# A change to a kernel

A Trainium2 kernel in raw Bass. Each change is traced through the code before it is run; then its result is given, and at the end why.

## The inputs

From the reference program:

~~~python
kernel_name = 'mk_seq_postln_d2_jaxref_r8_3eb1c5'
~~~

The reference program's inputs, by name, type and shape:

~~~text
L0_attn_x: float32 [16, 256, 128]
L0_attn_norm_scale: float32 [128]
L0_attn_wq: float32 [128, 16, 64]
L0_attn_wk: float32 [128, 16, 64]
L0_attn_wv: float32 [128, 16, 64]
L0_attn_w_out: float32 [16, 64, 128]
L0_attn_b_out: float32 [128]
L0_ffn_router_w: float32 [128, 8]
L0_ffn_router_b: float32 [8]
L0_ffn_sw1: float32 [128, 256]
L0_ffn_sb1: float32 [256]
L0_ffn_sw2: float32 [256, 128]
L0_ffn_sb2: float32 [128]
L0_ffn_rw1: float32 [8, 128, 256]
L0_ffn_rb1: float32 [8, 256]
L0_ffn_rw2: float32 [8, 256, 128]
L0_ffn_rb2: float32 [8, 128]
L1_attn_Wqkv: float32 [384, 128]
L1_attn_Wproj: float32 [128, 128]
L1_attn_bproj: float32 [128]
L1_ffn_router_w: float32 [8, 128]
L1_ffn_w1: float32 [8, 512, 128]
L1_ffn_w2: float32 [8, 128, 512]
~~~

## The kernel

This version passes the check below. Parts that the changes do not touch are left out, as marked.

~~~python
import concourse.bass as bass
from concourse import mybir
from contextlib import ExitStack
F32 = mybir.dt.float32
F32R = mybir.dt.float32r
ALU = mybir.AluOpType
ACT = mybir.ActivationFunctionType
AX = mybir.AxisListType
P = 128
ROWS, S, D = 16, 256, 128
NT = S // P
H, DH = 16, 64
HP = H // 2
E = 8
HID0, HID1 = 256, 512
M0, M1 = HID0 // P, HID1 // P
NH1, DH1 = 16, 8
SCALE = float(DH) ** -0.5
LN_EPS, RMS_EPS = 1e-5, 1e-6
SPLIT1 = 6
FIRST, LAST = 2, ROWS - 2
FILL_B = {(0, 1): ["D0p2"], (1, 0): ["WT0"], (1, 1): ["D0p3"], (2, 0): ["D0base"], (3, 0): ["X2T"], (3, 1): ["LQ0", "LQ1"]}
FILL_C = {(2, 1): ["D1e0"], (4, 1): ["D1e1"], (5, 1): ["D1e2"], (6, 1): ["D1e3"], (7, 0): ["D1e4"], (7, 1): ["D1e5"]}
def fill_units(it, s, place):
    b, c = 1 <= it <= ROWS, 2 <= it <= ROWS + 1
    return (FILL_B.get((s, place), []) if b else []) + (FILL_C.get((s, place), []) if c else [])
def pe_units(it):
# ... lines 28 to 30 left out
    turn = {"A": 0, "F": 0, "G": 1}
    def put(ring, *names, on=True):
        for name in names if on else ():
            banks = rings.get(ring, [ring])
            order.append((name, banks[turn.get(ring, 0) % len(banks)]))
            if ring in turn:
                turn[ring] += 1
# ... lines 38 to 71 left out
PRE = [("HT", "A0"), ("V0", "A1"), ("V1", "A0"), ("V2", "A1"), ("V3", "A0"), ("QK0", "A1"), ("QK1", "A0"), ("S0", "S0"), ("S1", "S1")]
BANKS = ["S0", "S1", "T0", "T1", "A0", "A1", "F0", "F1"]
def count_units(it):
    seen = {k: 0 for k in BANKS}
    for units in [PRE] + [pe_units(i) for i in range(it)]:
        for _, bank in units:
            seen[bank] += 1
    return seen
def number_units(units, seen):
    nth, per = {}, {k: 0 for k in BANKS}
    for name, bank in units:
        per[bank] += 1
        nth[name] = (bank, seen[bank] + per[bank])
    return nth, per
class Iteration:
    def __init__(self, it, step, banks):
        self.it, self.step, self.banks = it, step, banks
        self.a, self.b, self.c = it < ROWS, 1 <= it <= ROWS, 2 <= it <= ROWS + 1
        self.next = it < ROWS - 1
        self.nth, self.per = number_units(pe_units(it), count_units(it))
    def previous(self):
        if self.it == 0:
            return Before(self.banks)
        view = Iteration(self.it - 1, self.step, self.banks)
        view.per = self.per
        return view
    def at(self, lag, per, k):
        return (self.it - lag) * per + k + self.step * per
    def fill(self, name, before=0):
        bank, n = self.nth[name]
        return self.banks[bank][1], n - before + self.step * self.per[bank]
    def drain(self, name, before=0):
        bank, n = self.nth[name]
        return self.banks[bank][2], n - before + self.step * self.per[bank]
    def bank(self, name):
        return self.banks[self.nth[name][0]][0]
class Before(Iteration):
    def __init__(self, banks):
        self.it, self.step, self.banks = -1, 0, banks
        self.a = self.b = self.c = False
        self.next = True
        self.nth, self.per = number_units(PRE, {k: 0 for k in BANKS})
def transformer_blocks(nc, x_in, norm_scale, wq_in, wk_in, wv_in, wo_in, b_out_in,
# ... lines 115 to 117 left out
    with ctx:
        def sb(name, *shape):
            return ctx.enter_context(nc.sbuf_tensor(name, list(shape), F32))
        def split(name, *shape):
            return ctx.enter_context(nc.sbuf_tensor(name, list(shape), F32R))
        def sem(name):
            return ctx.enter_context(nc.semaphore(name))
# ... lines 125 to 141 left out
        down1 = sb("down1", P, E, M1, D)
        ident = sb("ident", P, P)
        table_load = sb("table_load", P, 1)
        minus_half, ln_eps, rms_eps, one_over_d = (sb(n, P, NT) for n in ("minus_half", "ln_eps", "rms_eps", "one_over_d"))
# ... lines 146 to 151 left out
        hT = split("hT_hi", P, S), split("hT_lo", P, S)
        values = sb("values", P, NT, H * DH)
        qk_hi, qk_lo = (split(n, P, 2, 2, S) for n in ("qk_hi", "qk_lo"))
        neg_max = sb("neg_max", P, H, NT)
        probs = sb("probs", P, 2, 2, NT, S)
        probsT = sb("probsT", P, 2, NT, S)
        row_sum = sb("row_sum", P, 2, 2 * NT)
        row_inv = sb("row_inv", P, 2, 2 * NT)
        oT = sb("oT", P, HP, S)
        x1 = sb("x1", P, NT, D)
        x1T = split("x1T_hi", P, S), split("x1T_lo", P, S)
        hid0 = sb("hid0", P, E + 1, M0, S)
        x2 = sb("x2", P, NT, D)
# ... lines 165 to 182 left out
        logits = [sb(f"logits{i}", P, NT, E) for i in range(2)]
        top8 = [sb(f"top8_{i}", P, NT, 8) for i in range(2)]
        top2 = [sb(f"top2_{i}", P, NT, 8) for i in range(2)]
        marked = [sb(f"marked{i}", P, NT, E) for i in range(2)]
        shifted = [sb(f"shifted{i}", P, NT, E) for i in range(2)]
        rexp = [sb(f"rexp{i}", P, NT, E) for i in range(2)]
        rsum = [sb(f"rsum{i}", P, NT) for i in range(2)]
        gates = [sb(f"gates{i}", P, NT, E + 1) for i in range(2)]
        stats = [sb(f"stats{i}", P, NT, 6) for i in range(4)]
        mv = [sb(f"mv{i}", P, NT, 2) for i in range(4)]
        var_eps = [sb(f"var_eps{i}", P, NT) for i in range(4)]
        std_inv = [sb(f"std_inv{i}", P, NT) for i in range(4)]
        banks = {}
        for n in BANKS:
            t = ctx.enter_context(nc.psum_tensor(f"bank_{n}", [P, 512], F32))
            banks[n] = (t, sem(f"filled_{n}"), sem(f"drained_{n}"))
        loaded = [sem(f"loaded{i}") for i in range(5)]
        consts_ready = sem("consts_ready")
        weights_rounded = sem("weights_rounded")
        weights_split = sem("weights_split")
        up_split = sem("up_split")
        qk_rounded = sem("qk_rounded")
        x_loaded = sem("x_loaded")
        sq_ready = sem("sq_ready")
        rms_ready = sem("rms_ready")
        h_ready = sem("h_ready")
        xplus_ready = sem("xplus_ready")
        probs_ready = sem("probs_ready")
        max_ready = sem("max_ready")
        stats_ready = [sem(f"stats_ready{i}") for i in range(4)]
        std_ready = [sem(f"std_ready{i}") for i in range(4)]
        ln_ready = [sem(f"ln_ready{i}") for i in range(4)]
        shifted_ready = [sem(f"shifted_ready{i}") for i in range(2)]
        rexp_ready = [sem(f"rexp_ready{i}") for i in range(2)]
        gates_ready = sem("gates_ready")
        x2plus_ready = sem("x2plus_ready")
        score_ready = sem("score_ready")
        exp1_ready = sem("exp1_ready")
        prod_ready = sem("prod_ready")
        pv1_ready = sem("pv1_ready")
        ao_ready = sem("ao_ready")
        stored = sem("stored")
        def run(eng, body, before=None):
            if before:
                before(Before(banks))
            for it in range(FIRST):
                body(Iteration(it, 0, banks))
            with eng.Fori(0, LAST - FIRST + 1) as step:
                body(Iteration(FIRST, step, banks))
            for it in range(LAST + 1, ROWS + 2):
                body(Iteration(it, 0, banks))
        def settled(eng, step):
            eng.drain()
        def half(i):
            return slice(i * NH1 // 2, (i + 1) * NH1 // 2)
        def head_pairs(t, hs):
            full = [P, hs.stop - hs.start, NH1, DH1]
            return (qkv1[:, t, hs, 0, :].rearrange("p h (a d) -> p h a d", a=1).broadcast_to(full),
                    qkv1[:, t, :, 1, :].rearrange("p (a g) d -> p a g d", a=1).broadcast_to(full))
        def weights_and_values(t, i):
            full = [P, NH1 // 2, DH1, NH1]
            return (score1[:, t, half(i)].rearrange("p h (a g) -> p h a g", a=1).broadcast_to(full),
                    qkv1[:, t, :, 2, :].rearrange("p g (a d) -> p a d g", a=1).broadcast_to(full))
        n_loads = [0] * 5
        def wait_weights(eng, v, group):
            first = {0: -1, 1: -1, 2: 0, 3: 1, 4: 1}[group]
            if v.it == first:
                eng.wait_ge(loaded[group], n_loads[group])
# ... lines 251 to 253 left out
            def load(group, dst, src):
                sp.dma_start(dst, src).then_inc(loaded[group], 16)
                n_loads[group] += 16
            def load_x(row):
                sp.dma_start(x_row[:], x_in[row, :, :].rearrange("(t p) d -> p t d", p=P)).then_inc(x_loaded, 16)
            def replicate(src, n):
                return bass.AP(src.tensor, src.offset, [[0, P], [1, n]])
# ... lines 261 to 283 left out
            def body(v):
                if v.next:
                    sp.wait_ge(h_ready, v.at(0, 1, 1))
                    sp.wait_ge(xplus_ready, v.at(0, 1, 1))
                    load_x(v.it + 1 + v.step)
                if v.c:
                    sp.wait_ge(ln_ready[3], v.at(2, 1, 1))
                    sp.dma_start(out[v.it - 2 + v.step, :, :].rearrange("(t p) d -> p t d", p=P), x4[:]).then_inc(stored, 16)
# ... lines 292 to 294 left out
        def _(pool):
            g = nc.gpsimd
            g.memset(ident[:], 0.0).then_inc(consts_ready, 1)
            pool.wait_ge(consts_ready, 1)
            g.affine_select(out=ident[:], in_=ident[:], compare_op=ALU.not_equal, fill=1.0, base=0,
# ... lines 300 to 309 left out
            def inverse_std(v, i, lag):
                pool.wait_ge(stats_ready[i], v.at(lag, 1, 1))
                settled(pool, g.tensor_tensor(var_eps[i][:], mv[i][:, :, 1], ln_eps[:], ALU.add))
                g.tensor_tensor(std_inv[i][:], var_eps[i][:], minus_half[:], ALU.pow).then_inc(std_ready[i], 1)
            def split_up_weights(group, *weights):
                pool.wait_ge(loaded[group], n_loads[group])
                for whole, (w_hi, _) in weights:
                    g.tensor_copy(w_hi[:], whole)
                pool.drain()
                for whole, (w_hi, w_lo) in weights:
                    ins = g.tensor_tensor(w_lo[:], whole, w_hi[:].bitcast(F32), ALU.subtract)
                ins.then_inc(up_split, 1)
            def rms(v):
                pool.wait_ge(sq_ready, v.at(-1, 1, 1))
                settled(pool, g.tensor_tensor(mean_sq[:], sum_sq[:], one_over_d[:], ALU.mult))
                settled(pool, g.tensor_tensor(mean_sq[:], mean_sq[:], rms_eps[:], ALU.add))
                g.tensor_tensor(rms_inv[:], mean_sq[:], minus_half[:], ALU.pow).then_inc(rms_ready, 1)
            def plus(v):
                wait_weights(pool, v, 1)
                pool.wait_ge(x_loaded, v.at(-1, 16, 16))
                if v.a:
                    pool.wait_ge(*v.drain("OUT"))
                g.tensor_tensor(x_plus[:], x_row[:], b_out[:, 0:1, :].broadcast_to([P, NT, D]), ALU.add).then_inc(xplus_ready, 1)
            def head_product(v):
                for t, i in ((0, 1), (1, 0), (1, 1))[0 if v.a else 1:]:
                    if (t, i) != (1, 1):
                        pool.wait_ge(*v.drain(f"LQ{t}"))
                    q, k = head_pairs(t, half(i))
                    settled(pool, g.tensor_tensor(prod[:, t, half(i)], q, k, ALU.mult))
                    ins = add_pairs(prod[:, t, half(i)], DH1)
                    if i == 1:
                        ins.then_inc(prod_ready, 1)
            def add_pairs(x, n):
                return g.tensor_tensor(x[:, :, :, 0:n // 2], x[:, :, :, 0:n // 2], x[:, :, :, n // 2:n], ALU.add)
            def value_product(v, t, halves=(0, 1)):
                pool.wait_ge(exp1_ready, v.at(1, NT, t + 1))
                for i in halves:
                    ins = g.tensor_tensor(pv1[:, t, half(i)], *weights_and_values(t, i), ALU.mult)
                    if t == 0:
                        pool.drain()
                    ins = add_pairs(pv1[:, t, half(i)], NH1) if t == 0 else ins
                    ins.then_inc(pv1_ready, 1)
            def body(v):
# ... lines 353 to 358 left out
                if v.b:
                    wait_weights(pool, v, 3)
                    inverse_std(v, 1, 1)
                    pool.wait_ge(ln_ready[1], v.at(1, 1, 1))
                    g.tensor_tensor(x3[:], x2[:], bproj[:, 0:1, :].broadcast_to([P, NT, D]), ALU.add).then_inc(x2plus_ready, 1)
                    head_product(v)
                    if v.a:
# ... lines 366 to 369 left out
                if v.b:
                    value_product(v, 1, (1,))
                if v.c:
                    inverse_std(v, 3, 2)
                if v.b:
                    inverse_std(v, 2, 1)
                if v.next:
                    plus(v)
            def before(v):
                rms(v)
                plus(v)
            run(pool, body, before)
        @block.scalar
        def _(act):
            sc = nc.scalar
            def squares_of(v):
                act.wait_ge(x_loaded, v.at(-1, 16, 16))
                for t in range(NT):
                    ins = sc.activation(h_row[:, t, :], x_row[:, t, :], ACT.Square, accum_out=sum_sq[:, t:t + 1])
                ins.then_inc(sq_ready, 1)
            def copy_out(v, name, dst, src):
                act.wait_ge(*v.fill(name))
                sc.activation(dst, src, ACT.Copy).then_inc(v.drain(name)[0], 1)
            def v_out(v, n):
                t, half = n // 2, n % 2
                copy_out(v, f"V{n}", values[:, t, half * 512:half * 512 + 512], v.bank(f"V{n}")[:, :])
            def o_out(v, s):
                copy_out(v, f"O{s}", oT[:, s, :], v.bank(f"O{s}")[:, 0:S])
            def qk_out(v, s):
                act.wait_ge(*v.fill(f"QK{s}"))
                sc.activation(qk_hi[:, s % 2], v.bank(f"QK{s}")[:, :].rearrange("p (a n) -> p a n", a=2), ACT.Copy).then_inc(qk_rounded, 1)
            def softmax_exp(v, h):
                unit = v.previous() if h < 2 else v
                act.wait_ge(max_ready, v.at(0, H, h + 1))
                for t in range(NT):
                    ins = sc.activation(probs[:, h // 2 % 2, h % 2, t, :], unit.bank(f"S{h}")[:, t * S:(t + 1) * S], ACT.Exp,
                                        bias=neg_max[:, h, t:t + 1],
                                        accum_out=row_sum[:, h // 2 % 2, h % 2 * NT + t:h % 2 * NT + t + 1])
                ins.then_inc(unit.drain(f"S{h}")[0], 1)
            def probsT_out(v, h):
                copy_out(v, f"T{h}", probsT[:, h % 2], v.bank(f"T{h}")[:, :].rearrange("p (k q) -> p k q", k=NT))
            def router_exp(v, i):
                lag = i + 1
                act.wait_ge(shifted_ready[i], v.at(lag, 1, 1))
                sc.activation(rexp[i][:], shifted[i][:], ACT.Exp).then_inc(rexp_ready[i], 1)
            def head_exp(v, t):
                act.wait_ge(score_ready, v.at(1, NT, t + 1))
                sc.activation(score1[:, t], score1[:, t], ACT.Exp, scale=1.0 / 8.0).then_inc(exp1_ready, 1)
            def gelu0(v, u):
                act.wait_ge(*v.fill(f"U0_{u}"))
                for m in range(M0):
                    ins = sc.activation(hid0[:, u, m, :], v.bank(f"U0_{u}")[:, m * S:(m + 1) * S], ACT.Gelu,
                                        bias=up0_b[:, u, m:m + 1])
                ins.then_inc(v.drain(f"U0_{u}")[0], 1)
            def gelu1(v, u):
                act.wait_ge(*v.fill(f"U1_{u}"))
                e, m = u // 2, u % 2 * 2
                sc.activation(hid1[:, e, m:m + 2, :], v.bank(f"U1_{u}")[:, :].rearrange("p (m n) -> p m n", m=2),
                              ACT.Gelu).then_inc(v.drain(f"U1_{u}")[0], 1)
            def transposed_probs(v, s):
                probsT_out(v, 2 * s)
                probsT_out(v, 2 * s + 1)
            def body(v):
# ... lines 433 to 438 left out
                if v.c:
                    router_exp(v, 1)
                for s in range(HP):
                    if v.a and s == HP - 2:
                        o_out(v, s - 1)
                        transposed_probs(v, s)
                    if v.a and s + 1 < HP:
                        softmax_exp(v, 2 * s + 2)
                    if v.b and s == 3:
                        copy_out(v, "X2T", x2T[:], v.bank("X2T")[:, 0:S])
                    if v.a and s + 1 < HP:
                        softmax_exp(v, 2 * s + 3)
                    if v.a and s >= 1 and s != HP - 2:
                        o_out(v, s - 1)
                    if v.b and s == 1:
                        copy_out(v, "WT0", gates0T, v.bank("WT0")[0:E + 1, 0:S])
                    if v.a and s != HP - 2:
                        transposed_probs(v, s)
                    if v.a and s + 3 < HP:
                        qk_out(v, s + 3)
                    if v.b and s == 3:
                        for t in range(NT):
                            copy_out(v, f"LQ{t}", qkv1[:, t].rearrange("p h c d -> p (h c d)"), v.bank(f"LQ{t}")[:, 0:3 * D])
                    if v.next and s == 1:
                        squares_of(v)
# ... lines 464 to 467 left out
                if v.a:
                    o_out(v, HP - 1)
                sc.activation(table_load[:], table_load[:], ACT.Gelu)
                if v.next:
                    for n in range(3):
                        v_out(v, n)
                if v.a:
                    for u in range(E + 1):
                        if v.b and u in (0, E // NT):
                            act.wait_ge(ao_ready, v.at(1, NT, u // (E // NT) + 1))
                        gelu0(v, u)
                if v.next:
                    v_out(v, 3)
                if v.b:
                    for u in range(2 * E):
                        gelu1(v, u)
            def before(v):
                squares_of(v)
                act.wait_ge(consts_ready, 2)
                for group, w, (w_hi, _), scale in zip((0, 1, 1), projections, (wv, wq, wk), (1.0, SCALE, 1.0)):
                    act.wait_ge(loaded[group], n_loads[group])
                    sc.activation(w_hi[:], w, ACT.Copy, scale=scale).then_inc(weights_rounded, 1)
                for n in range(4):
                    v_out(v, n)
            run(act, body, before)
        @block.vector
        def _(dve):
            ve = nc.vector
            dve.wait_ge(stored, 16)
            dve.wait_ge(consts_ready, 2)
            def head_max(v, h):
                dve.wait_ge(*v.fill(f"S{h}"))
                ve.tensor_reduce(neg_max[:, h, :], v.bank(f"S{h}")[:, :].rearrange("p (t k) -> p t k", t=NT),
                                 AX.X, ALU.max, negate=True).then_inc(max_ready, 1)
            def normalise(v, s):
                unit = v.previous() if s == 0 else v
                for j in range(2):
                    dve.wait_ge(*unit.drain(f"S{2 * s + j}"))
                settled(dve, ve.reciprocal(row_inv[:, s % 2, :], row_sum[:, s % 2, :]))
                for j in range(2):
                    for t in range(NT):
                        n = j * NT + t
                        ins = ve.tensor_scalar(probs[:, s % 2, j, t, :], probs[:, s % 2, j, t, :], row_inv[:, s % 2, n:n + 1],
                                               None, ALU.mult)
                    ins.then_inc(probs_ready, 1)
            def lower_qk(v, s):
                if s >= 2:
                    dve.wait_ge(qk_rounded, v.at(0, HP - 2, s - 1))
                ve.tensor_tensor(qk_lo[:, s % 2], v.bank(f"QK{s}")[:, :].rearrange("p (a n) -> p a n", a=2),
                                 qk_hi[:, s % 2].bitcast(F32), ALU.subtract).then_inc(v.drain(f"QK{s}")[0], 1)
            def split_weights(n):
                (w_hi, w_lo), scale = (wv, wq, wk)[n], (1.0, SCALE, 1.0)[n]
                dve.wait_ge(weights_rounded, n + 1)
                ve.scalar_tensor_tensor(w_lo[:], projections[n], scale, w_hi[:].bitcast(F32), ALU.mult, ALU.subtract).then_inc(weights_split, 1)
            def first_pair(v, s):
                dve.wait_ge(*v.fill(f"QK{s}"))
                settled(dve, ve.tensor_copy(qk_hi[:, s], v.bank(f"QK{s}")[:, :].rearrange("p (a n) -> p a n", a=2)))
                lower_qk(v, s)
            def ln_stats(v, i, y):
                for t in range(NT):
                    settled(dve, ve.bn_stats(stats[i][:, t, :], y[:, t, :]))
                for t in range(NT):
                    ins = ve.bn_aggr(mv[i][:, t, :], stats[i][:, t, :])
                ins.then_inc(stats_ready[i], 1)
            def ln_apply(v, i, x, lag):
                dve.wait_ge(std_ready[i], v.at(lag, 1, 1))
                for t in range(NT):
                    ins = ve.tensor_scalar(x[:, t, :], x[:, t, :], mv[i][:, t, 0:1], std_inv[i][:, t:t + 1],
                                           ALU.subtract, ALU.mult)
                ins.then_inc(ln_ready[i], 1)
            def route(v, i):
                for t in range(NT):
                    settled(dve, ve.max(top8[i][:, t, :], logits[i][:, t, :]))
                settled(dve, ve.tensor_copy(top2[i][:, :, 0:2], top8[i][:, :, 0:2]))
                for t in range(NT):
                    settled(dve, ve.match_replace(marked[i][:, t, :], top2[i][:, t, :], logits[i][:, t, :], -3.0e38))
                ve.tensor_tensor(shifted[i][:], logits[i][:], top8[i][:, :, 0:1].broadcast_to([P, NT, E]),
                                 ALU.subtract).then_inc(shifted_ready[i], 1)
                settled(dve, ve.tensor_tensor(marked[i][:], marked[i][:], logits[i][:], ALU.not_equal))
            def gate(v, i, lag):
                dve.wait_ge(rexp_ready[i], v.at(lag, 1, 1))
                settled(dve, ve.reduce_sum(rsum[i][:], rexp[i][:], AX.X))
                settled(dve, ve.reciprocal(rsum[i][:], rsum[i][:]))
                settled(dve, ve.tensor_tensor(marked[i][:], marked[i][:], rexp[i][:], ALU.mult))
                ins = ve.tensor_tensor(gates[i][:, :, 0:E], marked[i][:], rsum[i][:].rearrange("p (t a) -> p t a", a=1).broadcast_to([P, NT, E]),
                                       ALU.mult)
                if i == 0:
                    ins.then_inc(gates_ready, 1)
                settled(dve, ins)
            def mix(v, name, i, experts, acc, first, drain=True):
                dve.wait_ge(*v.fill(name))
                y = v.bank(name)[:, 0:len(experts) * NT * D].rearrange("p (j t d) -> p j t d", j=len(experts), t=NT)
                for j, e in enumerate(experts):
                    src = first if e == 0 else acc
                    for t in range(NT):
                        ins = ve.scalar_tensor_tensor(acc[:, t, :], y[:, j, t, :], gates[i][:, t, e:e + 1], src[:, t, :],
                                                      ALU.mult, ALU.add)
                    if e == experts[-1]:
                        ins.then_inc(v.drain(name)[0], 1)
                    if e != experts[-1] or drain:
                        settled(dve, ins)
            def head_product(v):
                dve.wait_ge(*v.drain("LQ0"))
                for i in range(1 if v.a else 2):
                    q, k = head_pairs(0, half(i))
                    ins = ve.tensor_tensor(prod[:, 0, half(i)], q, k, ALU.mult)
                    if i == 1:
                        ins.then_inc(prod_ready, 1)
                    settled(dve, ins)
            def value_product(v):
                for i in range(2):
                    ins = ve.tensor_tensor(pv1[:, 0, half(i)], *weights_and_values(0, i), ALU.mult)
                    ins.then_inc(pv1_ready, 1)
                    settled(dve, ins)
            def head_sum(v, t, i):
                if (t, i) != (0, 0):
                    dve.wait_ge(prod_ready, v.at(1, NT, t + 1))
                own = t == 0 and (i == 0 or not v.a)
                n = DH1 if own else DH1 // 2
                settled(dve, ve.reduce_sum(score1[:, t, half(i)], prod[:, t, half(i), :, 0:n], AX.X))
            def head_shift(v, t):
                settled(dve, ve.reduce_max(max1[:], score1[:, t], AX.X))
                ve.tensor_tensor(score1[:, t], score1[:, t], max1[:].rearrange("p (h a) -> p h a", a=1).broadcast_to([P, NH1, NH1]),
                                 ALU.subtract).then_inc(score_ready, 1)
            def head_softmax_sum(v, t):
                dve.wait_ge(exp1_ready, v.at(1, NT, t + 1))
                settled(dve, ve.reduce_sum(sum1[:, t], score1[:, t], AX.X))
                settled(dve, ve.reciprocal(inv1[:, t], sum1[:, t]))
            def head_mix(v, t, i):
                dve.wait_ge(pv1_ready, v.at(1, 2 * NT, 2 * t + i + 1))
                n = NH1 // 2 if v.a and t == 0 else NH1
                settled(dve, ve.reduce_sum(ao[:, t, half(i)], pv1[:, t, half(i), :, 0:n], AX.X))
            def head_divide(v, t):
                ve.tensor_tensor(ao[:, t], ao[:, t], inv1[:, t].rearrange("p (h a) -> p h a", a=1).broadcast_to([P, NH1, DH1]),
                                 ALU.mult).then_inc(ao_ready, 1)
            def input_norm(v):
                dve.wait_ge(rms_ready, v.at(-1, 1, 1))
                dve.wait_ge(x_loaded, v.at(-1, 16, 16))
                for t in range(NT):
                    ins = ve.tensor_scalar(h_row[:, t, :], x_row[:, t, :], rms_inv[:, t:t + 1], None, ALU.mult)
                ins.then_inc(h_ready, 1)
            def input_transposed(v):
                dve.wait_ge(*v.fill("HT"))
                settled(dve, ve.tensor_scalar(hT[0][:], v.bank("HT")[:, 0:S], nscale[:, 0:1], None, ALU.mult))
                ve.scalar_tensor_tensor(hT[1][:], v.bank("HT")[:, 0:S], nscale[:, 0:1], hT[0][:].bitcast(F32),
                                        ALU.mult, ALU.subtract).then_inc(v.drain("HT")[0], 1)
            def residual(v, name, y, x):
                dve.wait_ge(*v.fill(name))
                ve.tensor_tensor(y[:], v.bank(name)[:, 0:NT * D].rearrange("p (t d) -> p t d", t=NT),
                                 x[:], ALU.add).then_inc(v.drain(name)[0], 1)
                dve.drain()
            def transposed_out(v, name, xT=None, halves=None):
                dve.wait_ge(*v.fill(name))
                source = v.bank(name)[:, 0:S]
                if halves:
                    ins = ve.tensor_copy(halves[0][:], source)
                if xT:
                    ins = ve.tensor_copy(xT[:], source)
                if halves:
                    settled(dve, ins)
                    ins = ve.tensor_tensor(halves[1][:], source, halves[0][:].bitcast(F32), ALU.subtract)
                ins.then_inc(v.drain(name)[0], 1)
            def fill_out(v, s, place):
                for name in fill_units(v.it, s, place):
                    if name[:3] == "D0p":
                        p = int(name[3:])
                        mix(v, name, 0, (2 * p, 2 * p + 1), x2, x1, not v.a or p == 3)
                    if name == "D0base":
                        residual(v, name, x2, x2)
                        ln_stats(v, 1, x2)
                    if name[:3] == "D1e":
                        mix(v, name, 1, (int(name[3:]),), x4, x3, not v.a or s >= HP - 2)
            def body(v):
                if v.b:
                    gate(v, 0, 1)
                    mix(v, "D0p0", 0, (0, 1), x2, x1, not v.a)
                if v.a:
                    normalise(v, 0)
                for s in range(HP):
                    if v.b and s == 3:
                        ln_apply(v, 1, x2, 1)
                    if v.a and s + 1 < HP:
                        head_max(v, 2 * s + 2)
                        head_max(v, 2 * s + 3)
                    if v.a and s + 2 < HP:
                        lower_qk(v, s + 2)
                    if v.b and s == 0:
                        mix(v, "D0p1", 0, (2, 3), x2, x1, not v.a)
                    if s not in (0, 3, HP - 1):
                        fill_out(v, s - 1, 1)
                    fill_out(v, s, 0)
                    if v.a and s + 1 < HP:
                        normalise(v, s + 1)
                    if v.c and s == 1:
                        gate(v, 1, 2)
                        dve.wait_ge(stored, v.at(2, 16, 16))
                    if s in (2, HP - 2):
                        fill_out(v, s, 1)
                    if v.next and s == 3:
                        input_norm(v)
                    if v.next and s == HP - 2:
                        input_transposed(v)
                    if v.b and s == 4:
                        head_product(v)
                    if v.b and s in (5, 6):
                        head_sum(v, s - 5, 0)
                        head_sum(v, s - 5, 1)
                        head_shift(v, s - 5)
                if v.b:
                    head_softmax_sum(v, 0)
                    if not v.a:
                        value_product(v)
                fill_out(v, HP - 1, 1)
                if v.b:
                    head_mix(v, 0, 0)
                if v.a:
                    dve.wait_ge(xplus_ready, v.at(0, 1, 1))
                    residual(v, "OUT", x1, x_plus)
                    ln_stats(v, 0, x1)
                if v.b:
                    head_mix(v, 0, 1)
                    head_divide(v, 0)
                if v.c:
                    mix(v, "D1e6", 1, (6,), x4, x3)
                if v.a:
                    ln_apply(v, 0, x1, 0)
                if v.b:
                    head_softmax_sum(v, 1)
                if v.a:
                    transposed_out(v, "X1T", halves=x1T)
                if v.c:
                    mix(v, "D1e7", 1, (7,), x4, x3)
                if v.b:
                    head_mix(v, 1, 0)
                    head_mix(v, 1, 1)
                    head_divide(v, 1)
                if v.b:
                    transposed_out(v, "AOT", aoT)
                if v.c:
                    ln_stats(v, 3, x4)
                if v.b:
                    dve.wait_ge(x2plus_ready, v.at(1, 1, 1))
                    residual(v, "PROJ", x3, x3)
                    ln_stats(v, 2, x3)
                if v.a:
                    dve.wait_ge(*v.fill("R0"))
                    ve.tensor_tensor(logits[0][:], v.bank("R0")[:, 0:NT * E].rearrange("p (t e) -> p t e", t=NT),
                                     router0_b[:, 0:1, :].broadcast_to([P, NT, E]), ALU.add).then_inc(v.drain("R0")[0], 1)
                    dve.drain()
                if v.c:
                    ln_apply(v, 3, x4, 2)
# ... lines 719 to 725 left out
                if v.b:
                    dve.wait_ge(*v.fill("R1"))
                    ve.tensor_copy(logits[1][:], v.bank("R1")[:, 0:NT * E].rearrange("p (t e) -> p t e", t=NT)).then_inc(v.drain("R1")[0], 1)
                    dve.drain()
                    route(v, 1)
                if v.next:
# ... lines 732 to 734 left out
            def before(v):
                input_norm(v)
                split_weights(0)
                input_transposed(v)
                split_weights(1)
                split_weights(2)
                first_pair(v, 0)
                first_pair(v, 1)
                head_max(v, 0)
                head_max(v, 1)
            run(dve, body, before)
        @block.tensor
        def _(pe):
            te = nc.tensor
            pe.wait_ge(consts_ready, 2)
            def tokens(t):
                return slice(t * P, (t + 1) * P)
            def transpose_row(bank, src):
                for t in range(NT):
                    ins = te.transpose(bank[0:src.shape[2], tokens(t)], src[:, t, :], ident[:])
                return ins
            def wait_drained(v, name, source):
                if v.nth[source][0] != v.nth[name][0]:
                    pe.wait_ge(*v.drain(source))
            def parts(pair, columns):
                return pair[0][:, columns], pair[1][:, columns]
            def products(out, stationary, moving):
                (s_hi, s_lo), (m_hi, m_lo) = stationary, moving
                te.matmul(out, s_lo, m_hi, start=True, stop=False)
                te.matmul(out, s_hi, m_lo, start=False, stop=False)
                return te.matmul(out, s_hi, m_hi, start=False, stop=True)
            def unit(v, name):
                bank = v.bank(name)
                if name[0] == "V":
                    n = int(name[1:])
                    if n == 0:
                        if v.it < 0:
                            pe.wait_ge(weights_split, 1)
                        wait_drained(v, name, "HT")
                    t, half = tokens(n // 2), slice(n % 2 * 512, n % 2 * 512 + 512)
                    return products(bank[:, :], parts(hT, t), parts(wv, half))
                if name[:2] == "QK":
                    s = int(name[2:])
                    if s == 0:
                        if v.it < 0:
                            pe.wait_ge(weights_split, 3)
                    for n, w in enumerate((wq, wk)):
                        ins = products(bank[:, n * S:(n + 1) * S], parts(w, tokens(s)), parts(hT, slice(0, S)))
                    return ins
                if name[0] == "S":
                    h = int(name[1:])
                    s, r = h // 2, slice(h % 2 * DH, h % 2 * DH + DH)
                    if s == 1:
                        pe.wait_ge(*v.previous().drain("QK1"))
                    else:
                        wait_drained(v, name, f"QK{s}")
                    for t in range(NT):
                        ins = products(bank[:, t * S:(t + 1) * S], (qk_hi[r, s % 2, 0, tokens(t)], qk_lo[r, s % 2, 0, tokens(t)]),
                                       (qk_hi[r, s % 2, 1, :], qk_lo[r, s % 2, 1, :]))
                    return ins
                if name[0] == "T":
                    h = int(name[1:])
                    pe.wait_ge(probs_ready, v.at(0, H, h + 1))
                    for k in range(NT):
                        for t in range(NT):
                            ins = te.transpose(bank[:, k * S + t * P:k * S + (t + 1) * P], probs[:, h // 2 % 2, h % 2, t, tokens(k)], ident[:])
                    return ins
                if name == "OUT":
                    wait_weights(pe, v, 2)
                if name == "D0p0":
                    wait_weights(pe, v, 3)
                if name == "X3T":
                    wait_weights(pe, v, 4)
                if name == "OUT":
                    for t in range(NT):
                        for s in range(HP):
                            if t == 0 and s == HP - 1:
                                wait_drained(v, name, f"O{s}")
                            ins = te.matmul(bank[:, tokens(t)], oT[:, s, tokens(t)], wo[:, s, :], start=s == 0, stop=s == HP - 1)
                    return ins
                if name[0] == "O":
                    s = int(name[1:])
                    for j in range(2):
                        pe.wait_ge(*v.drain(f"T{2 * s + j}"))
                    for k in range(NT):
                        for j in range(2):
                            r = slice(j * DH, j * DH + DH)
                            ins = te.matmul(bank[r, 0:S], values[:, k, s * P + j * DH:s * P + j * DH + DH],
                                            probsT[:, j, k, :], start=k == 0, stop=k == NT - 1)
                    return ins
                if name == "X1T":
                    pe.wait_ge(ln_ready[0], v.at(0, 1, 1))
                    return transpose_row(bank, x1)
                if name == "X2T":
                    pe.wait_ge(ln_ready[1], v.at(1, 1, 1))
                    return transpose_row(bank, x2)
                if name == "X3T":
                    pe.wait_ge(ln_ready[2], v.at(1, 1, 1))
                    return transpose_row(bank, x3)
                if name == "HT":
                    pe.wait_ge(h_ready, v.at(-1, 1, 1))
                    return transpose_row(bank, h_row)
                if name in ("R0", "R1"):
                    for t in range(NT):
                        out = bank[:, t * E:(t + 1) * E]
                        if name == "R0":
                            ins = products(out, parts(x1T, tokens(t)), parts(router0, slice(0, E)))
                        else:
                            ins = te.matmul(out, x3T[:, tokens(t)], router1[:], start=True, stop=True)
                    return ins
                if name == "WT0":
                    pe.wait_ge(gates_ready, v.at(1, 1, 1))
                    return transpose_row(bank, gates[0])
                if name[:3] == "U0_":
                    e = int(name[3:])
                    if e == 0:
                        wait_drained(v, name, "X1T")
                        if v.it == 0:
                            pe.wait_ge(up_split, 1)
                    for m in range(M0):
                        ins = products(bank[:, m * S:(m + 1) * S], (up0[0][:, e, tokens(m)], up0[1][:, e, tokens(m)]), parts(x1T, slice(0, S)))
                    return ins
                if name[:3] == "U1_":
                    u = int(name[3:])
                    if u == 0:
                        wait_drained(v, name, "X3T")
                        if v.it == 1:
                            pe.wait_ge(up_split, 2)
                    for m in range(2):
                        out, columns = bank[:, m * S:(m + 1) * S], tokens(u % 2 * 2 + m)
                        if u // 2 < SPLIT1:
                            ins = products(out, (up1[0][:, u // 2, columns], up1[1][:, u // 2, columns]), parts(x3T_parts, slice(0, S)))
                        else:
                            ins = te.matmul(out, up1_whole[:, u // 2 - SPLIT1, columns], x3T[:], start=True, stop=True)
                    return ins
                if name == "D0base":
                    wait_drained(v, name, "WT0")
                    for t in range(NT):
                        for k in range(M0):
                            te.matmul(bank[:, tokens(t)], hid0[:, E, k, tokens(t)], down0[:, E, k, :], start=k == 0, stop=False)
                        ins = te.matmul(bank[:, tokens(t)], gates0T[:, tokens(t)], down0_b[:], start=False, stop=True)
                    return ins
                if name[:3] in ("D0p", "D1e"):
                    hid, down, m, n = ((hid0, down0, M0, 2), (hid1, down1, M1, 1))[int(name[1])]
                    for j in range(n):
                        e = n * int(name[3:]) + j
                        for t in range(NT):
                            for k in range(m):
                                ins = te.matmul(bank[:, (j * NT + t) * P:(j * NT + t + 1) * P], hid[:, e, k, tokens(t)],
                                                down[:, e, k, :], start=k == 0, stop=k == m - 1)
                    return ins
# ... lines 886 to 889 left out
                if name == "AOT":
                    pe.wait_ge(ao_ready, v.at(1, NT, NT))
                    return transpose_row(bank, ao[:].rearrange("p t h d -> p t (h d)"))
                assert name == "PROJ"
# ... lines 894 to 897 left out
            def body(v):
                for name, bank in (pe_units(v.it) if v.it >= 0 else PRE):
                    free, count = v.drain(name, before=1)
                    if v.it > 0 or count:
                        pe.wait_ge(free, count)
                    unit(v, name).then_inc(v.fill(name)[0], 1)
            run(pe, body, body)
def kernel(**inputs):
# ... lines 906 to 924 left out
    args = [nc.dram_tensor(k, v.shape, mb.dt.from_np(v.dtype), kind="ExternalInput").ap() for k, v in arrays.items()]
    out = nc.dram_tensor("out", (16, 256, 128), mb.dt.from_np(np.dtype("float32")), kind="ExternalOutput").ap()
# ... lines 927 to 930 left out
~~~

## The check

Each version is built for the chip and then run in the instruction-level simulator with its race detector on. The run must end, and the outputs must be finite and agree with the reference within bounds. A version can fail by a data race, a semaphore race, a deadlock, NaN or inf, wrong values, a read of memory that it has not written, or a refusal by the build. The simulator fills memory that was never written with NaN and refuses most reads of bytes that still belong to an earlier tile.

## Change 1, to the kernel above

~~~diff
--- before.py
+++ after.py
@@ -207,7 +207,8 @@
         rms_ready = sem("rms_ready")
         h_ready = sem("h_ready")
         xplus_ready = sem("xplus_ready")
-        probs_ready = sem("probs_ready")
+        inverse_ready = sem("inverse_ready")
+        o_copied = sem("o_copied")
         max_ready = sem("max_ready")
         stats_ready = [sem(f"stats_ready{i}") for i in range(4)]
         std_ready = [sem(f"std_ready{i}") for i in range(4)]
@@ -394,7 +395,8 @@
                 t, half = n // 2, n % 2
                 copy_out(v, f"V{n}", values[:, t, half * 512:half * 512 + 512], v.bank(f"V{n}")[:, :])
             def o_out(v, s):
-                copy_out(v, f"O{s}", oT[:, s, :], v.bank(f"O{s}")[:, 0:S])
+                act.wait_ge(*v.fill(f"O{s}"))
+                sc.activation(oT[:, s, :], v.bank(f"O{s}")[:, 0:S], ACT.Copy).then_inc(o_copied, 1)
             def qk_out(v, s):
                 act.wait_ge(*v.fill(f"QK{s}"))
                 sc.activation(qk_hi[:, s % 2], v.bank(f"QK{s}")[:, :].rearrange("p (a n) -> p a n", a=2), ACT.Copy).then_inc(qk_rounded, 1)
@@ -499,17 +501,14 @@
                 dve.wait_ge(*v.fill(f"S{h}"))
                 ve.tensor_reduce(neg_max[:, h, :], v.bank(f"S{h}")[:, :].rearrange("p (t k) -> p t k", t=NT),
                                  AX.X, ALU.max, negate=True).then_inc(max_ready, 1)
-            def normalise(v, s):
+            def inverse_sums(v, s):
                 unit = v.previous() if s == 0 else v
                 for j in range(2):
                     dve.wait_ge(*unit.drain(f"S{2 * s + j}"))
-                settled(dve, ve.reciprocal(row_inv[:, s % 2, :], row_sum[:, s % 2, :]))
-                for j in range(2):
-                    for t in range(NT):
-                        n = j * NT + t
-                        ins = ve.tensor_scalar(probs[:, s % 2, j, t, :], probs[:, s % 2, j, t, :], row_inv[:, s % 2, n:n + 1],
-                                               None, ALU.mult)
-                    ins.then_inc(probs_ready, 1)
+                ve.reciprocal(row_inv[:, s % 2, :], row_sum[:, s % 2, :]).then_inc(inverse_ready, 1)
+            def o_scale(v, s):
+                dve.wait_ge(o_copied, v.at(0, HP, s + 1))
+                ve.tensor_tensor(oT[:, s, :], oT[:, s, :], v.bank(f"O{s}")[:, S:2 * S], ALU.mult).then_inc(v.drain(f"O{s}")[0], 1)
             def lower_qk(v, s):
                 if s >= 2:
                     dve.wait_ge(qk_rounded, v.at(0, HP - 2, s - 1))
@@ -642,7 +641,7 @@
                     gate(v, 0, 1)
                     mix(v, "D0p0", 0, (0, 1), x2, x1, not v.a)
                 if v.a:
-                    normalise(v, 0)
+                    inverse_sums(v, 0)
                 for s in range(HP):
                     if v.b and s == 3:
                         ln_apply(v, 1, x2, 1)
@@ -651,13 +650,15 @@
                         head_max(v, 2 * s + 3)
                     if v.a and s + 2 < HP:
                         lower_qk(v, s + 2)
+                    if v.a and s >= 1:
+                        o_scale(v, s - 1)
                     if v.b and s == 0:
                         mix(v, "D0p1", 0, (2, 3), x2, x1, not v.a)
                     if s not in (0, 3, HP - 1):
                         fill_out(v, s - 1, 1)
                     fill_out(v, s, 0)
                     if v.a and s + 1 < HP:
-                        normalise(v, s + 1)
+                        inverse_sums(v, s + 1)
                     if v.c and s == 1:
                         gate(v, 1, 2)
                         dve.wait_ge(stored, v.at(2, 16, 16))
@@ -681,6 +682,7 @@
                 if v.b:
                     head_mix(v, 0, 0)
                 if v.a:
+                    o_scale(v, HP - 1)
                     dve.wait_ge(xplus_ready, v.at(0, 1, 1))
                     residual(v, "OUT", x1, x_plus)
                     ln_stats(v, 0, x1)
@@ -794,7 +796,7 @@
                     return ins
                 if name[0] == "T":
                     h = int(name[1:])
-                    pe.wait_ge(probs_ready, v.at(0, H, h + 1))
+                    pe.wait_ge(*(v.previous() if h < 2 else v).drain(f"S{h}"))
                     for k in range(NT):
                         for t in range(NT):
                             ins = te.transpose(bank[:, k * S + t * P:k * S + (t + 1) * P], probs[:, h // 2 % 2, h % 2, t, tokens(k)], ident[:])
@@ -814,6 +816,12 @@
                     return ins
                 if name[0] == "O":
                     s = int(name[1:])
+                    pe.wait_ge(inverse_ready, v.at(0, HP, s + 1))
+                    for t in range(NT):
+                        for j in range(2):
+                            n = j * NT + t
+                            te.matmul(bank[j * DH:j * DH + DH, S + t * P:S + (t + 1) * P],
+                                      row_inv[:, s % 2, n:n + 1].broadcast_to([P, DH]), ident[:], start=True, stop=True)
                     for j in range(2):
                         pe.wait_ge(*v.drain(f"T{2 * s + j}"))
                     for k in range(NT):
~~~

### Trace

1. Hunks in order.
- Semaphores: `probs_ready` goes; `inverse_ready` and `o_copied` come.
- `o_out`: ACT copies columns 0:S of bank O{s} to `oT[:, s, :]` and increments `o_copied` instead of the bank's drained semaphore.
- `normalise` becomes `inverse_sums` (`row_inv` only, no `probs` scaling, no drain) and `o_scale` (`oT` times bank columns S:2S, then the drain increment).
- DVE body: `inverse_sums(0)`; `o_scale(s-1)` in loops 1 to 7 after `lower_qk`; `inverse_sums(s+1)` at the old place.
- After the loop: `o_scale(7)` before `residual(v, "OUT", ...)`.
- PE unit T: waits on the drain of S{h}.
- PE unit O: waits on `inverse_ready`, then four matmuls into columns S:2S.
The order inside `pe_units` is left out, as are parts of the ACT and DVE bodies.

2. Arithmetic of the broadcast. The matmul gives `lhsT.T @ rhs`. With `row_inv[:, s % 2, n:n + 1].broadcast_to([P, DH])` as lhsT, every one of the 64 output partitions holds sum over p of row_inv[p]·ident[p,q] = row_inv[q]. For t=0,1 the columns are 256:384 and 384:512; for j=0,1 the partitions are 0:64 and 64:128. `n = j * NT + t` agrees with the exp's `h % 2 * NT + t`. `oT` has head j on the same 64 partitions and query tokens along columns, so the product divides each query's output by its own sum. Deferring the division past a linear product is exact apart from rounding. Exps are at most 1 after the max subtraction, so nothing overflows and each sum is at least about 1.

3. PSUM flags. Do the later `start=k == 0` matmuls harm columns 256:512? The Trainium skill's PSUM page says `first_mm` clears bits over the bank and written quadrants, not the data. The four broadcasts are single complete groups, issued first, so they need no further accumulation. For the real product, j=0 writes quadrants 0 and 1, and j=1 writes 2 and 3; the j=1 start leaves j=0's bits set for k=1. The bank is 512 fp32 wide, and 2·S = 512 fits.

4. Operands. The output at partition 64 with 64 columns is the form the product already takes. The stationary step of 0 is a free-dimension step; dim 0 still steps one row. `o_scale` has one PSUM input and one SBUF input, with output to SBUF in fp32, all from partition 0: legal on VectorE. In and out are the same elements of `oT`, so there is no shifted overlap.

5. Are T's inputs ready? `softmax_exp` increments `unit.drain(f"S{h}")` on the second exp, with `unit = v.previous() if h < 2 else v`; T waits on that same expression. For it=0, h=0 that is `Before`, S0, count 1. For the looped trip, `previous` takes `view.per = self.per`, so the step term matches. The raw `probs` has no other writer now, and PE reads what ACT has finished.

6. Does ACT overwrite `probs` while T reads? exp(2s+4) writes half s%2, last read by T{2s}. ACT itself waited for T{2s}'s fill in `probsT_out` in loop s, earlier than exp(2s+4) in loop s+1. Across iterations, T12 and T13 are copied before the next heads 0 and 1. Closed.

7. Does `row_sum` change under the reciprocal? The reciprocal for s waits for both S drains. The next writer is exp(2s+4), which waits for `max_ready` from head_max(2s+4), later on DVE's FIFO than the reciprocal. The dropped drain leaves no DVE reader of `row_inv`; PE reads it behind `inverse_ready`, whose increment is on the reciprocal itself.

8. Does the reciprocal for s+2 overwrite `row_inv` while O{s} reads it? `inverse_sums(2)` runs at the end of loop 1; `o_scale(0)` in loop 1 waits for `o_copied` ≥ 1, whose ACT copy waited for O0's fill, so the PE reads are complete. Middle: `inverse_sums(6)` in loop 5 follows `o_scale(4)`. Last: `inverse_sums(7)` in loop 6 follows `o_scale(5)`. The next iteration's 0 and 1 follow `o_scale(7)`. Closed in each case.

9. Counts. Both new semaphores rise 8 per iteration: `v.at(0, HP, s + 1)` gives 1..8 for it=0, 17..24 for it=2, plus 8 per step. One increment per O unit still reaches the bank's drained semaphore, now from DVE. Other units in that bank may be drained by ACT, but PE fills the next only after the previous drain, so increments of two engines cannot exchange places.

10. Bank conflict. `o_scale` reads after `o_copied`, so ACT has left the bank; PE is kept out until the drain that `o_scale` makes.

11. `oT` into OUT. O7 is covered by `wait_drained(v, name, f"O{s}")` or by the bank's own wait. What covers O6? Formerly the T15 drain also implied ACT's copy of O6; now DVE finishes it, so that chain no longer suffices. In a ring of two banks, the units O7 and OUT following O6 must reuse O6's bank, and `pe.wait_ge(free, count)` then waits for O6's drain. O0 to O5 precede it on DVE. This depends on OUT being in the same ring as O, in unprinted `pe_units`; the conditional in `wait_drained` allows for a shared bank. The next iteration's ACT write of `oT[:, 0]` waits for the O0 fill, behind OUT on PE.

12. Deadlock. In loop s, `o_scale(s-1)` needs ACT's `o_out(s-1)`, which comes after exps 2s+2 and 2s+3 (before them at s=6). Their maxima come earlier in the same DVE loop. O{s-1} needs `inverse_ready` s, made in loop s-2, and T drains from ACT loop s-1. If its bank predecessor is O{s-2}, DVE freed it in loop s-1; if it is a QK, `lower_qk` precedes `o_scale`. At s=7, HT is drained in loop 6 by `input_transposed`; two-bank rotation puts HT behind O4 or O5, both scaled by then.

13. Could a filler ahead of O{s-1} on PE need a drain that DVE makes only after `o_scale(s-1)`? D0p2 is drained in loop 1 after `o_scale(0)`; D0p3, its possible follower, has place (1,1), late in step 1. D1e4 follows D1e2, drained in loop 6 before `o_scale(6)`; D1e5 follows D1e3, likewise. The printed lines show no cycle; the precise PE order is left out.

14. End of iteration. `o_scale(7)` comes after `head_mix(v, 0, 0)`, which waits for Pool's `pv1_ready`; that hangs on exp1, not on V banks or OUT. ACT can wait for V0 while DVE frees O7's bank. No circle appears.

15. Weighing: arithmetic, flags, counts and buffer reuse close. The riskiest new access is PE's read of `oT[:, 6]` in OUT, closed by the ring wait `pe.wait_ge(free, count)` if OUT rotates with O; next is the filler order in step 13. No printed line leads to a failure, so a pass is forecast.

Verdict before the run: it passes the check (chance of passing: 80 in 100).

### Result

The version failed with a data race.

~~~text
RaceCondition: Single-core race (core 0)
READ(x2) without proper synchronization with prior op WRITE(x2) which is DVE instruction #83, but this READ is only synchronized with DVE instructions through #82.
Prior Instruction I-1479 : DVE TensorScalarPtr out=[dt.float32@x2_set:[[256, 128], [1, 128]]] in=[dt.float32@bank_F0_set+256:[[512, 128], [1, 128]], dt.float32@gates0_set+1:[[18, 128], [1, 1]], dt.float32@x2_set:[[256, 128], [1, 128]]] op0=AluOpType.mult reverse0=False op1=AluOpType.add reverse1=False apply_transpose=False is_tensor_scalar_addr=False is_scalar_tensor_tensor=True is_tensor_tensor_scan=False negate_second_output=False 
Current Instruction I-1491 : DVE TensorScalarPtr wait:S[filled_F1]>=4 out=[dt.float32@x2_set:[[256, 128], [1, 128]]] in=[dt.float32@bank_F1_set:[[512, 128], [1, 128]], dt.float32@gates0_set+2:[[18, 128], [1, 1]], dt.float32@x2_set:[[256, 128], [1, 128]]] op0=AluOpType.mult reverse0=False op1=AluOpType.add reverse1=False apply_transpose=False is_tensor_scalar_addr=False is_scalar_tensor_tensor=True is_tensor_tensor_scan=False negate_second_output=False 
~~~

## Trying a fix

The read of `x2` in I-1491 is the first `D0p1` instruction (`bank_F1`, `gates0_set+2`, expert 2). The write in I-1479, DVE #83, is expert 1, t=0 of `D0p0` (`bank_F0_set+256`, `gates0_set+1`); the reader is covered only through #82. `mix(v, "D0p0", ..., not v.a)` leaves out its closing drain when `v.a` holds. `settled` around the reciprocal in `normalise(v, 0)` supplied one before `D0p1`. `inverse_sums` issues that reciprocal bare, so no drain separates the two mixes. The same loss affects the accumulation of `x4` by the `D1e` fillers. A repair can drain DVE between successive mixes. Putting `settled` back in `inverse_sums` does this at every old place, while draining inside one mix would mend only that pair.

~~~diff
--- before.py
+++ after.py
@@ -506,5 +506,5 @@
                 for j in range(2):
                     dve.wait_ge(*unit.drain(f"S{2 * s + j}"))
-                ve.reciprocal(row_inv[:, s % 2, :], row_sum[:, s % 2, :]).then_inc(inverse_ready, 1)
+                settled(dve, ve.reciprocal(row_inv[:, s % 2, :], row_sum[:, s % 2, :]).then_inc(inverse_ready, 1))
             def o_scale(v, s):
                 dve.wait_ge(o_copied, v.at(0, HP, s + 1))
~~~

The reciprocal is issued with its increment, then DVE drains, so each undrained `mix` has finished before the next one reads `x2` or `x4`. `inverse_sums(1)` and `inverse_sums(2)` stand between `D0p1`, `D0p2` and `D0p3`; later calls separate the `D1e` mixes. No count or buffer changes, and the drain waits only for earlier DVE work. What remains is the order in unprinted `pe_units`: a filler placed before an O unit, or OUT outside O's ring, could still expose a second fault. Chance of passing: 80 in 100.

The patched version passed the check.

The run confirms that the drain in `inverse_sums` clears the reported race and that no second fault shows in the simulator; the patched version was not run on a chip. It cures the fault. For `x4` only `D1e2` to `D1e3` had lost its drain: `head_product` and `head_sum` drain between the earlier `D1e` mixes. Between `D0p2` and `D0p3`, `gate(v, 1, 2)` drains once `v.c` holds.

## Why change 1 failed

The deciding rule comes from the message: a DVE read of a buffer that DVE wrote needs synchronization, and queue order alone is not counted. Before the change, the drain after the reciprocal in `normalise` protected `x2` as well.

On a chip, the Trainium skill's VectorE page measured that one intervening DVE op already removes stale same-engine reads. Several stand here, so likely only the checker objects; this pair was not run on a chip.

The trace in hindsight. Step 7 fell short. Its sentence "The dropped drain leaves no DVE reader of `row_inv`" is true of `row_inv`, but the step took the removed drain to serve only the reciprocal's own result. On DVE, `eng.drain()` settles all earlier DVE work, not only the reciprocal, and the printed `if e != experts[-1] or drain` shows that some accumulations skip their own closing drain. Walking DVE from `D0p0` to `D0p1` at it=1 would have shown the gap.

Step 15 is therefore false where it says "No printed line leads to a failure": the printed DVE body shows the two mixes with no drain between them.

To carry over. When a change removes a drain, list at least every earlier undrained write on that engine and its next same-engine reader, not only the result the drain was attached to; a conditional `drain=False` elsewhere may rely on it.
